# Table clearing split into pieces, with most of it moved from the setup phase into the edge-scatter phase, and a new early schedule of adds

A Trainium2 kernel in raw Bass, reviewed for correctness before it was run.

## The reference

~~~python
import numpy as np
import jax
import jax.numpy as jnp
def _softmax(x, axis=-1):
    return jax.nn.softmax(x, axis=axis)
def _gelu(x):
    return jax.nn.gelu(x, approximate=True)
def _silu(x):
    return jax.nn.silu(x)
def _sigmoid(x):
    return jax.nn.sigmoid(x)
def _layernorm(x, axis=-1, eps=1e-05):
    m = jnp.mean(x, axis=axis, keepdims=True)
    v = jnp.var(x, axis=axis, keepdims=True)
    return (x - m) / jnp.sqrt(v + eps)
def _scatter_add(tgt, idx, src, axis=0):
    return tgt.at[idx].add(src)
def _segment_sum(src, seg, n):
    return jax.ops.segment_sum(src, seg, n)
kernel_name = 'mk_gnn_resnorm_d2_gnn_r8_f06fcd'
def setup_inputs(seed: int=0):
    np.random.seed(seed)
    _w = jnp.asarray
    def _rec_inputs():
        import jax
        import jax.numpy as jnp
        _gk = jax.random.key(seed)
        x = -0.0003713 + 1 * jax.random.normal(jax.random.fold_in(_gk, 1), (12500, 128), jnp.float32)
        _s = jax.random.randint(jax.random.fold_in(_gk, 2), (100000,), 0, 12500, jnp.int32)
        _d = jax.random.randint(jax.random.fold_in(_gk, 3), (100000,), 0, 12500, jnp.int32)
        _loop = jnp.arange(12500, dtype=jnp.int32)
        src = jnp.concatenate([_s, _d, _loop])
        dst = jnp.concatenate([_d, _s, _loop])
        _o = jnp.argsort(dst, stable=True)
        src = src[_o]
        dst = dst[_o]
        edge_attr_128 = -8.16379e-05 + 0.999858 * jax.random.normal(jax.random.fold_in(_gk, 12), (212500, 128), jnp.float32)
        edge_weight = jax.random.uniform(jax.random.fold_in(_gk, 13), (212500,), jnp.float32, 0.0, 1)
        return (x, src, dst, edge_attr_128, edge_weight)
    x, src, dst, edge_attr_128, edge_weight = _rec_inputs()
    def _L0_gnn_setup():
        import jax, jax.numpy as jnp
        import numpy as np
        N_NODES = 12500
        key = jax.random.key(seed)
        k1, k2, k3, k4, k5 = jax.random.split(key, 5)
        E = 400000
        F_IN, F_OUT = (128, 128)
        x = jax.random.normal(k1, (N_NODES, F_IN), dtype=jnp.float32)
        row = jax.random.randint(k2, (E,), 0, N_NODES, dtype=jnp.int32)
        col = jax.random.randint(k3, (E,), 0, N_NODES, dtype=jnp.int32)
        edge_vals = jax.random.uniform(k4, (E,), dtype=jnp.float32)
        limit = float(np.sqrt(6.0 / (F_IN + F_OUT)))
        W = jax.random.uniform(k5, (F_IN, F_OUT), dtype=jnp.float32, minval=-limit, maxval=limit)
        b = jnp.zeros((F_OUT,), dtype=jnp.float32)
        return {'x': x, 'row': row, 'col': col, 'edge_vals': edge_vals, 'W': W, 'b': b}
    _L0_gnn_all = _L0_gnn_setup()
    _L0_gnn_in = {k: v for k, v in _L0_gnn_all.items() if k in ('W', 'b')}
    del _L0_gnn_all
    def _L1_gnn_setup():
        import jax, jax.numpy as jnp
        import numpy as np
        LN_EPS = 1e-05
        N, E, D = (6250, 100000, 128)
        H = 4 * D
        key = jax.random.key(seed)
        ks = jax.random.split(key, 8)
        h = jax.random.normal(ks[0], (N, D), dtype=jnp.float32)
        e_ij = jax.random.normal(ks[1], (E, D), dtype=jnp.float32)
        src = jax.random.randint(ks[2], (E,), 0, N, dtype=jnp.int32)
        dst = jax.random.randint(ks[3], (E,), 0, N, dtype=jnp.int32)
        W1 = jax.random.normal(ks[4], (D, H), dtype=jnp.float32) / np.sqrt(D)
        b1 = jnp.zeros((H,), dtype=jnp.float32)
        W2 = jax.random.normal(ks[5], (H, D), dtype=jnp.float32) / np.sqrt(H)
        b2 = jnp.zeros((D,), dtype=jnp.float32)
        gamma = jnp.ones((D,), dtype=jnp.float32)
        beta = jnp.zeros((D,), dtype=jnp.float32)
        return {'h': h, 'e_ij': e_ij, 'src': src, 'dst': dst, 'W1': W1, 'b1': b1, 'W2': W2, 'b2': b2, 'gamma': gamma, 'beta': beta}
    _L1_gnn_all = _L1_gnn_setup()
    _L1_gnn_in = {k: v for k, v in _L1_gnn_all.items() if k in ('W1', 'b1', 'W2', 'b2', 'gamma', 'beta')}
    del _L1_gnn_all
    return {'x': x, 'src': src, 'dst': dst, 'edge_attr_128': edge_attr_128, 'edge_weight': edge_weight, 'L0_gnn_W': _L0_gnn_in['W'], 'L0_gnn_b': _L0_gnn_in['b'], 'L1_gnn_W1': _L1_gnn_in['W1'], 'L1_gnn_b1': _L1_gnn_in['b1'], 'L1_gnn_W2': _L1_gnn_in['W2'], 'L1_gnn_b2': _L1_gnn_in['b2'], 'L1_gnn_gamma': _L1_gnn_in['gamma'], 'L1_gnn_beta': _L1_gnn_in['beta']}
def reference(x, src, dst, edge_attr_128, edge_weight, L0_gnn_W, L0_gnn_b, L1_gnn_W1, L1_gnn_b1, L1_gnn_W2, L1_gnn_b2, L1_gnn_gamma, L1_gnn_beta):
    import jax
    import jax.numpy as jnp
    def _L0_gnn_ref(x, row, col, edge_vals, W, b):
        import jax, jax.numpy as jnp
        import numpy as np
        N_NODES = 12500
        gathered = edge_vals[:, None] * x[col]
        ax = jax.ops.segment_sum(gathered, row, num_segments=N_NODES)
        return ax @ W + b
    def _L1_gnn_ref(h, e_ij, src, dst, W1, b1, W2, b2, gamma, beta):
        import jax, jax.numpy as jnp
        import numpy as np
        LN_EPS = 1e-05
        N = h.shape[0]
        neigh = jax.ops.segment_sum(h[src], dst, num_segments=N)
        u_edge = jax.ops.segment_sum(e_ij, dst, num_segments=N)
        u = neigh + u_edge
        hid = jax.nn.relu(u @ W1 + b1)
        out = hid @ W2 + b2 + h
        mean = jnp.mean(out, axis=-1, keepdims=True)
        var = jnp.var(out, axis=-1, keepdims=True)
        normed = (out - mean) * jax.lax.rsqrt(var + LN_EPS)
        return normed * gamma + beta
    x = _layernorm(x + _L0_gnn_ref(x, src, dst, edge_weight, L0_gnn_W, L0_gnn_b), axis=-1)
    x = _layernorm(x + _L1_gnn_ref(x, edge_attr_128, src, dst, L1_gnn_W1, L1_gnn_b1, L1_gnn_W2, L1_gnn_b2, L1_gnn_gamma, L1_gnn_beta), axis=-1)
    return x
_drawn_inputs = setup_inputs
def setup_inputs(seed=0):
    import zlib
    import numpy as np
    out = dict(_drawn_inputs(seed))
    spreads = {'L0_gnn_b': (0.0, 0.1),
     'L1_gnn_b1': (0.0, 0.767),
     'L1_gnn_b2': (0.0, 0.537),
     'L1_gnn_gamma': (1.0, 0.2),
     'L1_gnn_beta': (0.0, 0.1)}
    factors = {}
    for name, (base, spread) in spreads.items():
        noise = np.random.default_rng([zlib.crc32(name.encode()), seed]).standard_normal(out[name].shape)
        drawn = base * np.exp(spread * noise) if base else spread * noise
        out[name] = jnp.asarray(drawn.astype(out[name].dtype))
    for name, factor in factors.items():
        out[name] = (out[name] * factor).astype(out[name].dtype)
    return out
~~~

## The kernel before

This version passed the check below.

Parts that the change does not touch are left out, as marked.

~~~python
import concourse.bass as bass
from concourse import mybir
from contextlib import ExitStack
F32 = mybir.dt.float32
I32 = mybir.dt.int32
ALU = mybir.AluOpType
ACT = mybir.ActivationFunctionType
AX = mybir.AxisListType
P = 128
COLS = 8
GROUP = COLS * P
HALF = 4
WIN = 128
TABLES = 4
DEPTH = 4
EPS = 1e-5
EARLY = 8
def early_table(i):
    for k in range(1, TABLES):
        if i < 5 * k:
            return i % k
        i -= 5 * k
    return TABLES - 1 - i % TABLES
class Shapes:
    def __init__(self, x, edge_attr, w1):
        self.nodes, self.feat = x.shape
        self.edges = edge_attr.shape[0]
        self.hidden = w1.shape[1]
        assert self.feat == P and self.hidden % P == 0
        self.groups = 2 * -(-self.edges // (2 * GROUP))
        self.cols = self.groups * COLS
        self.pads = self.groups * GROUP - self.edges
        self.tail = self.edges - (self.groups - 1) * GROUP
        assert 0 < self.tail < GROUP
        self.rows = P * (-(-self.nodes // P) + 1)
        self.zero_repeats = next(n for n in range(10, 0, -1) if self.nodes % n == 0)
        self.spare_len = self.rows - self.nodes
        assert self.spare_len <= self.nodes // self.zero_repeats
        self.chunk = HALF * P
        self.chunks = -(-self.nodes // self.chunk)
        self.lag = self.groups // 2 - HALF * (self.chunks - 1)
        assert self.lag > 0
        assert self.chunks % DEPTH == 1
def allocator(nc, ctx, whole):
    sb = lambda name, shape, dt=F32: ctx.enter_context(nc.sbuf_tensor(name, shape, dt))
    ps = lambda name, shape: ctx.enter_context(nc.psum_tensor(name, shape, F32))
    sem = lambda name: whole.enter_context(nc.semaphore(name))
    return sb, ps, sem
class Kept:
    def __init__(self, nc, ctx, s):
        sb, _, self_sem = allocator(nc, ctx, ctx)
        self.whole = ctx
        self.ident = sb("ident", [P, P])
        self.ones = sb("ones", [P, P])
        self.earlier = sb("earlier", [P, P])
        self.iota = sb("iota", [P, P])
        self.spare = sb("spare", [P, 1])
        self.src_f = sb("src_f", [P, s.cols + 3 * HALF])
        self.dst_f = sb("dst_f", [P, s.cols])
        self.rel = sb("rel", [P, s.cols + 2 * HALF])
        self.weight = sb("weight", [P, s.cols])
        self.base = sb("base", [1, s.groups], I32)
        self.outside = sb("outside", [1, 1], I32)
        self.w = sb("w_sb", [P, P])
        self.b = sb("b_sb", [1, P])
        self.w1 = sb("w1_sb", [P, s.hidden])
        self.b1 = sb("b1_sb", [P, s.hidden // P])
        self.w2 = sb("w2_sb", [P, s.hidden // P, P])
        self.b2 = sb("b2_sb", [1, P])
        self.gamma = sb("gamma_sb", [1, P])
        self.beta = sb("beta_sb", [1, P])
        self.b_all = sb("b_all", [P, P])
        self.gamma_all = sb("gamma_all", [P, P])
        self.beta_all = sb("beta_all", [P, P])
        self.eps = sb("eps_sb", [P, 1])
        self.src_over = sb("src_over", [P, s.cols])
        self.zeros = sb("zeros_sb", [P, s.nodes // s.zero_repeats])
        self.turn = self_sem("turn")
        self.zeros_set = self_sem("zeros_set")
        self.cleared = [self_sem(f"cleared{t}") for t in range(TABLES)]
def passed(engine, kept):
    engine.sem_inc(kept.turn)
def spare_rows(s, table):
    return table[s.nodes:s.rows, :].rearrange("r f -> (r f)").rearrange("(p c) -> p c", p=P)
def prepare(nc, s, kept, src, dst, weight, w, b, w1, b1, w2, b2, gamma, beta, x1_rows, tables):
    with ExitStack() as ctx:
        sb, ps, sem = allocator(nc, ctx, kept.whole)
        src_i = sb("src_i", [P, s.cols], I32)
        dst_i = sb("dst_i", [P, s.cols], I32)
        base_f = sb("base_f", [1, s.groups])
        under = sb("under", [P, s.cols])
        over = sb("over", [P, s.cols])
        count = sb("count", [P, 1])
        ps_base = ps("ps_base", [P, 512])
        ps_count = ps("ps_count", [P, 512])
        ps_gamma = ps("ps_gamma", [P, 512])
        consts_set = sem("consts_set")
        masks_ready = sem("masks_ready")
        indices_loaded = sem("indices_loaded")
        weights_loaded = sem("weights_loaded")
        rows_zeroed = sem("rows_zeroed")
        floats_ready = sem("floats_ready")
        base_ready = sem("base_ready")
        base_spread = sem("base_spread")
        rel_ready = sem("rel_ready")
        marks_ready = sem("marks_ready")
        marks_joined = sem("marks_joined")
        count_ready = sem("count_ready")
        total_ready = sem("total_ready")
        least_ready = sem("least_ready")
        early_ready = sem("early_ready")
        least = sb("least", [1, s.groups])
        early = sb("early", [1, s.groups])
        early_count = sb("early_count", [1, 1])
        gamma_spread = sem("gamma_spread")
        finished = sem("finished")
        block = ctx.enter_context(nc.Block())
        @block.sync
        def _(sp):
            sp.dma_start(src_i[:], src).then_inc(indices_loaded, 16)
            sp.dma_start(dst_i[:], dst).then_inc(indices_loaded, 16)
            sp.dma_start(kept.weight[:], weight).then_inc(weights_loaded, 16)
            sp.wait_ge(weights_loaded, 16 * 9)
        @block.scalar
        def _(act):
            act.dma_start(kept.w[:], w).then_inc(weights_loaded, 16)
            act.dma_start(kept.w1[:], w1).then_inc(weights_loaded, 16)
            act.dma_start(kept.w2[:], w2.rearrange("(j p) f -> p j f", p=P)).then_inc(weights_loaded, 16)
            act.dma_start(kept.b1[:], b1).then_inc(weights_loaded, 16)
            for row, vector in ((kept.b, b), (kept.b2, b2), (kept.gamma, gamma), (kept.beta, beta)):
                act.dma_start(row[:], vector).then_inc(weights_loaded, 16)
            act.wait_ge(kept.zeros_set, 1)
            act.dma_start(spare_rows(s, x1_rows), kept.zeros[:, 0:s.spare_len]).then_inc(rows_zeroed, 16)
            for t, table in enumerate(tables):
                nodes = table[0:s.nodes, :].rearrange("r f -> (r f)").rearrange("(p r c) -> p r c", p=P, r=s.zero_repeats)
                act.dma_start(nodes, kept.zeros[:].unsqueeze(1).to_broadcast([P, s.zero_repeats, s.nodes // s.zero_repeats]))\
                   .then_inc(kept.cleared[t], 16)
            act.wait_ge(rows_zeroed, 16)
        @block.gpsimd
        def _(pool):
            pool.memset(kept.ident[:], 0.0).then_inc(consts_set, 1)
            pool.memset(kept.ones[:], 1.0).then_inc(consts_set, 1)
            pool.memset(kept.eps[:], EPS).then_inc(consts_set, 1)
            pool.wait_ge(consts_set, 3)
            pool.affine_select(out=kept.ident[:], in_=kept.ident[:], compare_op=ALU.not_equal, fill=1.0,
                               base=0, pattern=[[-1, P]], channel_multiplier=1).then_inc(masks_ready, 1)
            pool.affine_select(out=kept.earlier[:], in_=kept.ones[:], compare_op=ALU.is_gt, fill=0.0,
                               base=0, pattern=[[-1, P]], channel_multiplier=1).then_inc(masks_ready, 1)
            pool.iota(kept.iota[:], pattern=[[1, P]], base=0, channel_multiplier=0,
                      allow_small_or_imprecise_dtypes=True).then_inc(masks_ready, 1)
            pool.iota(least[:].rearrange("p (j u) -> p j u", u=2), pattern=[[P, s.groups // 2], [0, 2]],
                      base=P * (1 - s.lag), channel_multiplier=0,
                      allow_small_or_imprecise_dtypes=True).then_inc(least_ready, 1)
            pool.iota(kept.spare[:], pattern=[[1, 1]], base=s.nodes, channel_multiplier=1,
                      allow_small_or_imprecise_dtypes=True).then_inc(masks_ready, 1)
        @block.vector
        def _(dve):
            dve.memset(kept.zeros[:], 0.0).then_inc(kept.zeros_set, 1)
            dve.memset(kept.src_f[:, s.cols:], 0.0).then_inc(floats_ready, 1)
            dve.memset(kept.rel[:, s.cols:], 0.0).then_inc(floats_ready, 1)
            dve.wait_ge(indices_loaded, 32)
            dve.tensor_copy(kept.src_f[:, 0:s.cols], src_i[:]).then_inc(floats_ready, 1)
            dve.tensor_copy(kept.dst_f[:], dst_i[:]).then_inc(floats_ready, 1)
            dve.wait_ge(floats_ready, 4)
            firsts = kept.dst_f[0:1, :].rearrange("p (g k) -> p g k", k=COLS)[:, :, 0]
            dve.tensor_scalar(base_f[:], firsts, float(s.nodes - WIN), 0.0, ALU.min, ALU.max).then_inc(base_ready, 1)
            dve.wait_ge(base_ready, 1)
            dve.tensor_copy(kept.base[:], base_f[:]).then_inc(base_ready, 1)
            dve.wait_ge(base_spread, 1)
            dve.tensor_tensor(kept.rel[:, 0:s.cols].rearrange("p (g k) -> p g k", k=COLS),
                              kept.dst_f[:].rearrange("p (g k) -> p g k", k=COLS),
                              ps_base[:, 0:s.groups].unsqueeze(2).to_broadcast([P, s.groups, COLS]),
                              ALU.subtract).then_inc(rel_ready, 1)
            dve.wait_ge(rel_ready, 1)
# ... lines 175 to 206 left out
def load_edge_group(sp, s, edge_attr, out, g, loaded, lots_loaded):
    if not isinstance(g, int) or g < s.groups - 1:
        rows = edge_attr[bass.ds(g * GROUP, GROUP), :].rearrange("(p k) f -> p (k f)", p=P)
        sp.dma_start(out, rows).then_inc(loaded, 16)
        return
    whole, part = divmod(s.tail, COLS)
    used = part * s.feat
# ... lines 214 to 221 left out
    for to, rows in lots:
        sp.dma_start(to, rows).then_inc(lots_loaded, 16)
    sp.wait_ge(lots_loaded, 16 * len(lots))
    sp.sem_inc(loaded, 16)
def general_edges(nc, s, kept, name, rows_from, gather_at, limit, scatter_at, edge_attr, table):
    with ExitStack() as ctx:
        sb, ps, sem = allocator(nc, ctx, kept.whole)
        index = sb(f"{name}_index", [P, 1], I32)
# ... lines 230 to 258 left out
        def _(sp):
            if edge_attr is not None:
                with sp.Fori(0, s.groups - 1) as g:
                    load_edge_group(sp, s, edge_attr, attr[:], g, attr_loaded, lots_loaded)
                    sp.wait_ge(value_ready, g * COLS + COLS)
# ... lines 264 to 266 left out
        def _(pool):
            with pool.Fori(0, s.groups) as g:
                for k in range(COLS):
                    n = g * COLS + (k + 1)
# ... lines 271 to 276 left out
                    passed(pool, kept)
                    pool.indirect_dma_start(table, bass.IndirectOffsetOnAxis(target[:, 0:1], 0), summed[:], None,
                                            compute_op=ALU.add).then_inc(rows_added, 16)
                    pool.wait_ge(rows_added, n * 16)
                    passed(pool, kept)
        @block.vector
        def _(dve):
            with dve.Fori(0, s.groups) as g:
                if edge_attr is not None:
                    dve.wait_ge(attr_loaded, g * 16 + 16)
                    passed(dve, kept)
                for k in range(COLS):
                    n = g * COLS + (k + 1)
                    col = bass.ds(g * COLS + k, 1)
                    dve.tensor_scalar(index[:], gather_at[:, col], float(limit), None, ALU.min).then_inc(index_ready, 1)
                    dve.tensor_scalar(to[:], scatter_at[:, col], float(s.nodes), None, ALU.min).then_inc(to_ready, 1)
                    dve.wait_ge(at_spread, n)
                    dve.tensor_scalar(same[:], ps_at[:, 0:P], to[:], None, ALU.is_equal).then_inc(same_ready, 1)
# ... lines 295 to 311 left out
        def _(pe):
            with pe.Fori(0, s.groups) as g:
                for k in range(COLS):
                    n = g * COLS + (k + 1)
                    pe.wait_ge(to_ready, n)
                    pe.matmul(ps_at[:, 0:P], to[:].to_broadcast([P, P]), kept.ident[:], start=True, stop=True).then_inc(at_spread, 1)
                    pe.wait_ge(value_ready, n)
                    pe.matmul(ps_sum[:, 0:P], same[:], value[:], start=True, stop=True).then_inc(sum_ready, 1)
        @block.scalar
        def _(act):
            with act.Fori(0, s.groups) as g:
                for k in range(COLS):
                    n = g * COLS + (k + 1)
                    act.wait_ge(sum_ready, n)
                    act.activation(summed[:], ps_sum[:, 0:P], ACT.Copy).then_inc(summed_ready, 1)
def scatter_edges(nc, s, kept, x, tables):
    halves = 2 * s.groups
    with ExitStack() as ctx:
        sb, ps, sem = allocator(nc, ctx, kept.whole)
        window = sb("s_window", [P, 2, P])
        at = sb("s_at", [P, 2, HALF])
        hot = sb("s_hot", [P, 2, HALF, WIN])
        same = sb("s_same", [P, 2, HALF, P])
        repeat = sb("s_repeat", [P, HALF, P])
        repeats = sb("s_repeats", [P, HALF])
        back = sb("s_back", [P, HALF])
        target = sb("s_target", [P, 4, HALF], I32)
        mixed = sb("s_mixed", [P, 2, HALF, P])
        rows = sb("s_rows", [P, 4, HALF, P])
        iota = ps("s_iota", [P, WIN])
        ps_at = [ps(f"s_ps_at{i}", [P, HALF * P]) for i in range(2)]
        ps_mix = [ps(f"s_ps_mix{i}", [P, HALF * P]) for i in range(2)]
        ps_rows = [ps(f"s_ps_rows{i}", [P, HALF * P]) for i in range(2)]
        window_loaded = [sem(f"s_window_loaded{i}") for i in range(2)]
        at_ready = sem("s_at_ready")
        at_spread = sem("s_at_spread")
        hot_ready = sem("s_hot_ready")
        same_ready = sem("s_same_ready")
        iota_ready = sem("s_iota_ready")
        repeats_ready = sem("s_repeats_ready")
        back_ready = sem("s_back_ready")
        target_ready = sem("s_target_ready")
        mix_summed = sem("s_mix_summed")
        mixed_ready = sem("s_mixed_ready")
        rows_summed = sem("s_rows_summed")
        rows_ready = sem("s_rows_ready")
        turns = sem("s_turns")
        added = [sem(f"s_added{t}") for t in range(TABLES)]
        block = ctx.enter_context(nc.Block())
        def steps(engine, one):
            with engine.Fori(0, s.groups // 2) as j:
                for u in range(2):
                    for h in range(2):
                        one(j, u, h, j * 4 + (2 * u + h))
        @block.sync
        def _(sp):
            with sp.Fori(0, s.groups // 2) as j:
                for u in range(2):
                    sp.wait_ge(rows_summed, j * 4 + (2 * u + 2))
                    passed(sp, kept)
                    first = sp.value_load(kept.base[0:1, bass.ds(j * 2 + u, 1)], min_val=0, max_val=s.nodes - WIN)
                    sp.dma_start(window[:, u, :], x[bass.ds(first, WIN), :]).then_inc(window_loaded[u], 16)
        @block.tensor
        def _(pe):
            pe.sem_inc(mix_summed, 2)
            pe.sem_inc(rows_summed, 4)
            pe.sem_inc(at_spread, 1)
            def spread(n, i):
                pe.wait_ge(at_ready, n + 1)
                for t in range(HALF):
                    done = pe.matmul(ps_at[i][:, t * P:(t + 1) * P], at[:, i, t:t + 1].to_broadcast([P, P]),
                                     kept.ident[:], start=True, stop=True)
                done.then_inc(at_spread, 1)
            def one(j, u, h, n):
                pe.wait_ge(hot_ready, n * HALF + HALF)
                pe.wait_ge(same_ready, n + 2)
                for t in range(HALF):
                    done = pe.matmul(ps_mix[h][:, t * P:(t + 1) * P], hot[:, h, t, :], same[:, h, t, :],
                                     start=True, stop=True)
                done.then_inc(mix_summed, 1)
                spread(n + 1, 1 - h)
                if h == 0:
                    pe.wait_ge(window_loaded[u], j * 16 + 16)
                pe.wait_ge(rows_ready, n + 1)
                pe.wait_ge(mixed_ready, n + 1)
                for t in range(HALF):
                    done = pe.matmul(ps_rows[h][:, t * P:(t + 1) * P], mixed[:, h, t, :], window[:, u, :],
                                     start=True, stop=True)
                done.then_inc(rows_summed, 1)
            spread(0, 0)
            steps(pe, one)
        @block.vector
        def _(dve):
            dve.sem_inc(same_ready, 1)
            dve.tensor_copy(iota[:], kept.iota[:]).then_inc(iota_ready, 1)
            dve.wait_ge(iota_ready, 1)
            def one(j, u, h, n):
                q = 2 * u + h
                cols = bass.ds(n * HALF, HALF)
# ... lines 411 to 420 left out
                dve.tensor_tensor(same[:, h], ps_at[h][:].rearrange("p (t e) -> p t e", e=P),
                                  kept.src_f[:, cols].unsqueeze(2).to_broadcast([P, HALF, P]), ALU.is_equal).then_inc(same_ready, 1)
                dve.wait_ge(repeats_ready, n * HALF + HALF)
                dve.scalar_tensor_tensor(out=back[:], in0=repeats[:], scalar=1.0, in1=kept.src_over[:, cols],
                                         op0=ALU.min, op1=ALU.mult).then_inc(back_ready, 1)
                dve.wait_ge(turns, n * HALF + HALF)
                dve.wait_ge(back_ready, n + 1)
                dve.tensor_tensor(target[:, q], kept.src_f[:, cols], back[:], ALU.subtract).then_inc(target_ready, 1)
            steps(dve, one)
        @block.scalar
        def _(act):
            act.sem_inc(rows_ready, 2)
            def take(n, i):
                act.activation(at[:, i, :], kept.src_f[:, bass.ds(n * HALF, HALF)], ACT.Copy).then_inc(at_ready, 1)
            take(0, 0)
            def one(j, u, h, n):
                act.wait_ge(at_spread, n + 1)
                passed(act, kept)
                take(n + 1, 1 - h)
                act.wait_ge(rows_summed, n + 3)
                act.wait_ge(mix_summed, n + 3)
                act.activation(mixed[:, h], ps_mix[h][:].rearrange("p (t e) -> p t e", e=P), ACT.Copy).then_inc(mixed_ready, 1)
                act.wait_ge(rows_summed, n + 5)
                act.wait_ge(turns, n * HALF + HALF)
                act.activation(rows[:, 2 * u + h], ps_rows[h][:].rearrange("p (t f) -> p t f", f=P), ACT.Copy).then_inc(rows_ready, 1)
            steps(act, one)
        @block.gpsimd
        def _(pool):
            pool.sem_inc(turns, 3 * HALF)
            for t in range(TABLES):
                pool.dma_start(spare_rows(s, tables[t]), kept.zeros[:, 0:s.spare_len]).then_inc(added[t], 16)
            def add(q, tile, t):
                pool.indirect_dma_start(tables[t], bass.IndirectOffsetOnAxis(target[:, q, tile:tile + 1], 0), rows[:, q, tile, :],
                                        None, compute_op=ALU.add).then_inc(added[t], 16)
            adds = [1] * TABLES
            for n in range(EARLY):
                pool.wait_ge(rows_ready, n + 3)
                pool.wait_ge(target_ready, n + 1)
                for tile in range(HALF):
                    t = early_table(n * HALF + tile)
                    if adds[t] == 1:
                        pool.wait_ge(kept.cleared[t], 16)
                    pool.wait_ge(added[t], 16 * adds[t])
                    pool.sem_inc(turns, 1)
                    add(n % 4, tile, t)
                    adds[t] += 1
            with pool.Fori(EARLY // 4, s.groups // 2) as j:
                for q in range(4):
                    n = j * 4 + q
                    pool.wait_ge(rows_ready, n + 3)
                    passed(pool, kept)
                    pool.wait_ge(target_ready, n + 1)
                    passed(pool, kept)
                    for t in range(TABLES):
                        pool.wait_ge(added[t], n * 16 + 16 * (adds[t] - EARLY))
                        pool.sem_inc(turns, 1)
                        add(q, t, t)
            for t in range(TABLES):
                pool.wait_ge(added[t], 16 * (halves - EARLY + adds[t]))
def gather_edges(nc, s, kept, x1_rows, edge_attr, ut, x1_sb, out):
    J = s.hidden // P
    with ExitStack() as ctx:
        sb, ps, sem = allocator(nc, ctx, kept.whole)
        index = sb("r_index", [P, 4, HALF], I32)
        rows = sb("r_rows", [P, 4, HALF, P])
        attr = sb("r_attr", [P, 2, COLS * P])
        hot = sb("r_hot", [P, 4, HALF, WIN])
        ps_sum = [ps(f"r_ps_sum{i}", [P, HALF * P]) for i in range(2)]
        index_ready = sem("r_index_ready")
        rows_gathered = [sem(f"r_rows_gathered{i}") for i in range(4)]
        attr_loaded = [sem(f"r_attr_loaded{i}") for i in range(2)]
        lots_loaded = sem("r_lots_loaded")
        hot_ready = sem("r_hot_ready")
        used = sem("r_used")
        sums_cleared = sem("r_sums_cleared")
        sums_added = sem("r_sums_added")
        hid = sb("r_hid", [P, J, P])
        own_bank = ps("r_own_bank", [P, 4 * P])
        iota, unit = own_bank[:, 0:P], own_bank[:, P:2 * P]
        val = own_bank[:, 2 * P:4 * P].rearrange("p (k f) -> p k f", k=2)
        iota_ready = sem("r_iota_ready")
        y = sb("r_y", [P, P])
        stats = sb("r_stats", [P, 2, 6])
# ... lines 504 to 521 left out
        block = ctx.enter_context(nc.Block())
        def steps(engine, one, beside):
            def pair(j, block):
                for q in range(4):
                    one(j, q // 2, q % 2, j * 4 + q, (lambda: beside(q, *block)) if block else lambda: None)
            with engine.Fori(0, s.lag) as j:
                pair(j, None)
            with engine.Fori(s.lag, s.groups // 2) as j:
                i = j - s.lag
                pair(j, (i, i * P, i))
            left = -(-(s.nodes - (s.chunks - 1) * s.chunk) // P)
            for k in range(left):
                for q in range(4):
                    beside(q, s.groups // 2 - s.lag + k, s.nodes - (left - k) * P, s.chunks * HALF - left + k)
        @block.sync
        def _(sp):
            def load(g, u):
                sp.wait_ge(used, g * 2 + 2)
                passed(sp, kept)
                load_edge_group(sp, s, edge_attr, attr[:, u], g, attr_loaded[u], lots_loaded)
            with sp.Fori(0, s.groups // 2 - 1) as j:
                for u in range(2):
                    load(j * 2 + u, u)
# ... lines 545 to 547 left out
        def _(pool):
            with pool.Fori(0, s.groups // 2) as j:
                for q in range(4):
                    n = j * 4 + q
# ... lines 552 to 589 left out
        def _(act):
# ... lines 591 to 615 left out
            steps(act, one, beside)
            blocks = s.groups // 2 - s.lag + -(-(s.nodes - (s.chunks - 1) * s.chunk) // P)
            act.wait_ge(y_stored, 16 * blocks + 16)
        @block.vector
        def _(dve):
# ... lines 621 to 626 left out
            def one(j, u, h, n, beside):
# ... lines 628 to 630 left out
                if h == 1:
                    first = dve.value_load(kept.base[0:1, bass.ds(j * 2 + u, 1)], min_val=0, max_val=s.nodes - WIN)
                    into = ut[:, bass.ds(first, WIN)]
                    dve.wait_ge(sums_added, j * 2 + (u + 2))
# ... lines 635 to 674 left out
def first_norm(nc, s, kept, x, x1_sb, tables, x1_rows):
    T = len(tables)
    with ExitStack() as ctx:
        sb, ps, sem = allocator(nc, ctx, kept.whole)
        part = sb("part", [P, DEPTH, T, HALF, P])
# ... lines 680 to 701 left out
        block = ctx.enter_context(nc.Block())
        last = s.nodes - s.chunk
        def start(c):
            return last if isinstance(c, int) and c == s.chunks - 1 else c * s.chunk
        def rows(table, c):
            return table[bass.ds(start(c), s.chunk), :].rearrange("(t p) f -> p t f", p=P)
        def each(engine, ahead, one):
            ahead(0, 0)
            with engine.Fori(0, s.chunks // DEPTH) as j:
                for q in range(DEPTH):
                    ahead(j * DEPTH + (q + 1), (q + 1) % DEPTH)
# ... lines 713 to 715 left out
        def _(sp):
            def load_parts(c, q):
                for t in range(T):
                    sp.dma_start(part[:, q, t], rows(tables[t], c)).then_inc(part_loaded[q], 16)
            def load_x(c, q):
                sp.dma_start(xin[:, q], rows(x, c)).then_inc(xin_loaded[q], 16)
# ... lines 722 to 738 left out
            if s.chunks > 2 * DEPTH:
                with sp.Fori(1, s.chunks // DEPTH - 1) as j:
                    for q in range(DEPTH):
                        step(j * DEPTH + (q + 1 - DEPTH), (q + 1) % DEPTH)
# ... lines 743 to 806 left out
        def _(pool):
            def add_bias(c, q):
                pool.wait_ge(xin_loaded[q], (c - q) * (16 // DEPTH) + 16)
                passed(pool, kept)
                pool.tensor_tensor(xin[:, q], xin[:, q], kept.b_all[:].unsqueeze(1).to_broadcast([P, HALF, P]), ALU.add).then_inc(biased, 1)
            add_bias(0, 0)
            with pool.Fori(0, s.chunks // DEPTH) as j:
                for q in range(DEPTH):
                    add_bias(j * DEPTH + (q + 1), (q + 1) % DEPTH)
def perceptron(nc, s, kept, ut, x1_sb, out):
    J = s.hidden // P
    with ExitStack() as ctx:
        sb, ps, sem = allocator(nc, ctx, kept.whole)
        hid = sb("hid", [P, J, s.chunk])
# ... lines 821 to 844 left out
        def start(c):
            return s.nodes - s.chunk if isinstance(c, int) and c == s.chunks - 1 else c * s.chunk
        def each(engine, one):
            with engine.Fori(0, s.chunks // 2) as j:
                one(j * 2, 0)
                one(j * 2 + 1, 1)
# ... lines 851 to 879 left out
        def _(dve):
# ... lines 881 to 894 left out
            def one(c, u):
# ... lines 896 to 901 left out
                dve.wait_ge(normed, c * HALF + HALF)
                dve.tensor_tensor(g[:], g[:], kept.gamma_all[:].unsqueeze(1).to_broadcast([P, HALF, P]), ALU.mult).then_inc(scaled, 1)
                dve.wait_ge(scaled, c + 1)
                dve.tensor_tensor(g[:], g[:], kept.beta_all[:].unsqueeze(1).to_broadcast([P, HALF, P]), ALU.add).then_inc(shifted, 1)
                dve.wait_ge(shifted, c + 1)
                dve.tensor_tensor(h[:], g[:], own, ALU.add).then_inc(joined, 1)
# ... lines 908 to 929 left out
def transposed_sums(nc, s, kept, u_table, ut):
    with ExitStack() as ctx:
        sb, ps, sem = allocator(nc, ctx, kept.whole)
        rows = sb("u_rows", [P, HALF, P])
        ps_t = ps("ps_ut", [P, s.chunk])
        rows_loaded = sem("u_rows_loaded")
        turned = sem("u_turned")
        copied = sem("u_copied")
        block = ctx.enter_context(nc.Block())
        def start(c):
            return s.nodes - s.chunk if isinstance(c, int) else c * s.chunk
        def each(engine, one):
            with engine.Fori(0, s.chunks - 1) as c:
                one(c)
            one(s.chunks - 1)
        @block.sync
        def _(sp):
            def one(c):
                sp.dma_start(rows[:], u_table[bass.ds(start(c), s.chunk), :].rearrange("(t p) f -> p t f", p=P)).then_inc(rows_loaded, 16)
                sp.wait_ge(copied, c + 1)
                passed(sp, kept)
            each(sp, one)
        @block.tensor
        def _(pe):
            def one(c):
                pe.wait_ge(rows_loaded, c * 16 + 16)
                for t in range(HALF):
                    done = pe.matmul(ps_t[:, t * P:(t + 1) * P], rows[:, t, :], kept.ident[:], start=True, stop=True)
                done.then_inc(turned, 1)
            each(pe, one)
        @block.vector
        def _(dve):
            def one(c):
                dve.wait_ge(turned, c + 1)
                passed(dve, kept)
                dve.tensor_copy(ut[:, bass.ds(start(c), s.chunk)], ps_t[:]).then_inc(copied, 1)
            each(dve, one)
            dve.wait_ge(copied, s.chunks)
def zero_spare_rows(nc, s, kept, tables):
    with ExitStack() as ctx:
        sb, ps, sem = allocator(nc, ctx, kept.whole)
        spare_zeroed = sem("spare_zeroed")
        block = ctx.enter_context(nc.Block())
        @block.sync
        def _(sp):
            for table in tables:
                sp.dma_start(spare_rows(s, table), kept.zeros[:, 0:s.spare_len]).then_inc(spare_zeroed, 16)
            sp.wait_ge(spare_zeroed, 16 * len(tables))
            for t in range(len(tables)):
                sp.wait_ge(kept.cleared[t], 16)
def zero_tables(nc, s, kept, name, tables):
    with ExitStack() as ctx:
        sb, ps, sem = allocator(nc, ctx, kept.whole)
        zeros = sb(f"{name}_zeros", [P, s.rows])
        zeros_set = sem(f"{name}_zeros_set")
        zeroed = sem(f"{name}_zeroed")
        block = ctx.enter_context(nc.Block())
        @block.vector
        def _(dve):
            dve.memset(zeros[:], 0.0).then_inc(zeros_set, 1)
        @block.sync
        def _(sp):
            sp.wait_ge(zeros_set, 1)
            for table in tables:
                sp.dma_start(table.rearrange("(p c) f -> p (c f)", p=P), zeros[:]).then_inc(zeroed, 16)
            sp.wait_ge(zeroed, 16 * len(tables))
def gnn(nc, x, src, dst, edge_attr, weight, w, b, w1, b1, w2, b2, gamma, beta, out):
    s = Shapes(x, edge_attr, w1)
    scratch = lambda name: nc.dram_tensor(name, (s.rows, s.feat), F32, kind="Internal").ap()
    tables = [scratch(f"ax_part{t}") for t in range(TABLES)]
    x1_rows, u_table = scratch("x1_rows"), scratch("u_table")
    with ExitStack() as ctx:
        kept = Kept(nc, ctx, s)
        prepare(nc, s, kept, src, dst, weight, w, b, w1, b1, w2, b2, gamma, beta, x1_rows, tables)
        outside = lambda: nc.values_load(kept.outside[0:1, 0:1], min_val=0, max_val=s.edges)
        with nc.If(outside() > 0):
            zero_spare_rows(nc, s, kept, tables)
            general_edges(nc, s, kept, "g0", x, kept.dst_f, s.nodes - 1, kept.src_f, None, tables[0])
        with nc.Else():
            scatter_edges(nc, s, kept, x, tables)
        x1_sb = ctx.enter_context(nc.sbuf_tensor("x1_sb", [P, s.chunks * HALF, P], F32))
        first_norm(nc, s, kept, x, x1_sb, tables, x1_rows)
        ut = ctx.enter_context(nc.sbuf_tensor("ut", [P, s.nodes], F32))
        with nc.If(outside() > 0):
            zero_tables(nc, s, kept, "z1", [u_table])
            general_edges(nc, s, kept, "g1", x1_rows, kept.src_f, s.nodes, kept.dst_f, edge_attr, u_table)
            transposed_sums(nc, s, kept, u_table, ut)
            perceptron(nc, s, kept, ut, x1_sb, out)
        with nc.Else():
            gather_edges(nc, s, kept, x1_rows, edge_attr, ut, x1_sb, out)
def kernel(**inputs):
    import numpy as np
    import concourse.bacc as bacc
    from concourse.bass_utils import run_bass_kernel_spmd
    n, e = inputs["x"].shape[0], inputs["src"].shape[0]
    groups = 2 * -(-e // (2 * GROUP))
    def columns(a, pad):
        full = np.full(groups * GROUP, pad, np.asarray(a).dtype)
        full[:e] = a
        return np.ascontiguousarray(full.reshape(groups, P, COLS).transpose(1, 0, 2).reshape(P, groups * COLS))
    arrays = {
        "x": np.asarray(inputs["x"]),
        "src": columns(inputs["src"], n),
        "dst": columns(inputs["dst"], 2 * n),
        "edge_attr": np.asarray(inputs["edge_attr_128"]),
        "weight": columns(inputs["edge_weight"], 0),
        "w": np.asarray(inputs["L0_gnn_W"]),
        "b": np.asarray(inputs["L0_gnn_b"]).reshape(1, -1),
        "w1": np.asarray(inputs["L1_gnn_W1"]),
        "b1": np.ascontiguousarray(np.asarray(inputs["L1_gnn_b1"]).reshape(-1, P).T),
        "w2": np.asarray(inputs["L1_gnn_W2"]),
        "b2": np.asarray(inputs["L1_gnn_b2"]).reshape(1, -1),
        "gamma": np.asarray(inputs["L1_gnn_gamma"]).reshape(1, -1),
# ... lines 1043 to 1045 left out
    aps = [nc.dram_tensor(f"{k}_dram", a.shape, mybir.dt.from_np(a.dtype), kind="ExternalInput").ap()
           for k, a in arrays.items()]
    y = nc.dram_tensor("y_dram", arrays["x"].shape, F32, kind="ExternalOutput").ap()
    gnn(nc, *aps, y)
    result = run_bass_kernel_spmd(nc, [{f"{k}_dram": a for k, a in arrays.items()}], core_ids=[0])
    return result.results[0]["y_dram"]
~~~

## The change

The four partial-sum tables in DRAM are no longer cleared by one DMA each, all issued during setup. Table 0 is cleared in ten pieces during setup. The sync queue clears tables 1 to 3 piece by piece during the scatter, with about three pieces under way at a time so that window loads are not stuck behind a long clear. The first sixteen adds use only the tables that are ready first, and the rotation over all four starts once table 3 is clear.

~~~diff
--- before.py
+++ after.py
@@ -13,15 +13,16 @@
 WIN = 128
 TABLES = 4
 DEPTH = 4
 EPS = 1e-5
-EARLY = 8
+UNDER_WAY = 3
+EARLY = 4
 def early_table(i):
-    for k in range(1, TABLES):
-        if i < 5 * k:
+    for k in range(1, TABLES - 1):
+        if i < 3 * k:
             return i % k
-        i -= 5 * k
-    return TABLES - 1 - i % TABLES
+        i -= 3 * k
+    return i % (TABLES - 1)
 class Shapes:
     def __init__(self, x, edge_attr, w1):
         self.nodes, self.feat = x.shape
         self.edges = edge_attr.shape[0]
@@ -32,11 +33,11 @@
         self.pads = self.groups * GROUP - self.edges
         self.tail = self.edges - (self.groups - 1) * GROUP
         assert 0 < self.tail < GROUP
         self.rows = P * (-(-self.nodes // P) + 1)
-        self.zero_repeats = next(n for n in range(10, 0, -1) if self.nodes % n == 0)
+        self.pieces = next(n for n in range(10, 0, -1) if self.nodes % n == 0)
         self.spare_len = self.rows - self.nodes
-        assert self.spare_len <= self.nodes // self.zero_repeats
+        assert self.spare_len <= self.nodes // self.pieces
         self.chunk = HALF * P
         self.chunks = -(-self.nodes // self.chunk)
         self.lag = self.groups // 2 - HALF * (self.chunks - 1)
         assert self.lag > 0
@@ -73,16 +74,19 @@
         self.gamma_all = sb("gamma_all", [P, P])
         self.beta_all = sb("beta_all", [P, P])
         self.eps = sb("eps_sb", [P, 1])
         self.src_over = sb("src_over", [P, s.cols])
-        self.zeros = sb("zeros_sb", [P, s.nodes // s.zero_repeats])
+        self.zeros = sb("zeros_sb", [P, s.nodes // s.pieces])
         self.turn = self_sem("turn")
         self.zeros_set = self_sem("zeros_set")
         self.cleared = [self_sem(f"cleared{t}") for t in range(TABLES)]
 def passed(engine, kept):
     engine.sem_inc(kept.turn)
 def spare_rows(s, table):
     return table[s.nodes:s.rows, :].rearrange("r f -> (r f)").rearrange("(p c) -> p c", p=P)
+def clear_piece(engine, s, kept, tables, t, piece):
+    nodes = tables[t][0:s.nodes, :].rearrange("r f -> (r f)").rearrange("(p r c) -> p r c", p=P, r=s.pieces)
+    engine.dma_start(nodes[:, piece, :], kept.zeros[:]).then_inc(kept.cleared[t], 16)
 def prepare(nc, s, kept, src, dst, weight, w, b, w1, b1, w2, b2, gamma, beta, x1_rows, tables):
     with ExitStack() as ctx:
         sb, ps, sem = allocator(nc, ctx, kept.whole)
         src_i = sb("src_i", [P, s.cols], I32)
@@ -130,12 +134,10 @@
             for row, vector in ((kept.b, b), (kept.b2, b2), (kept.gamma, gamma), (kept.beta, beta)):
                 act.dma_start(row[:], vector).then_inc(weights_loaded, 16)
             act.wait_ge(kept.zeros_set, 1)
             act.dma_start(spare_rows(s, x1_rows), kept.zeros[:, 0:s.spare_len]).then_inc(rows_zeroed, 16)
-            for t, table in enumerate(tables):
-                nodes = table[0:s.nodes, :].rearrange("r f -> (r f)").rearrange("(p r c) -> p r c", p=P, r=s.zero_repeats)
-                act.dma_start(nodes, kept.zeros[:].unsqueeze(1).to_broadcast([P, s.zero_repeats, s.nodes // s.zero_repeats]))\
-                   .then_inc(kept.cleared[t], 16)
+            for piece in range(s.pieces):
+                clear_piece(act, s, kept, tables, 0, piece)
             act.wait_ge(rows_zeroed, 16)
         @block.gpsimd
         def _(pool):
             pool.memset(kept.ident[:], 0.0).then_inc(consts_set, 1)
@@ -364,14 +366,28 @@
                     for h in range(2):
                         one(j, u, h, j * 4 + (2 * u + h))
         @block.sync
         def _(sp):
-            with sp.Fori(0, s.groups // 2) as j:
+            def load_windows(j):
                 for u in range(2):
                     sp.wait_ge(rows_summed, j * 4 + (2 * u + 2))
                     passed(sp, kept)
                     first = sp.value_load(kept.base[0:1, bass.ds(j * 2 + u, 1)], min_val=0, max_val=s.nodes - WIN)
                     sp.dma_start(window[:, u, :], x[bass.ds(first, WIN), :]).then_inc(window_loaded[u], 16)
+            def clear(t, piece):
+                if piece >= UNDER_WAY:
+                    sp.wait_ge(kept.cleared[t], 16 * (piece - UNDER_WAY + 1))
+                elif t > 1:
+                    sp.wait_ge(kept.cleared[t - 1], 16 * (s.pieces - UNDER_WAY + piece + 1))
+                clear_piece(sp, s, kept, tables, t, piece)
+            load_windows(0)
+            for t in range(1, TABLES):
+                for piece in range(s.pieces):
+                    clear(t, piece)
+                    if (t, piece) == (1, 1):
+                        load_windows(1)
+            with sp.Fori(2, s.groups // 2) as j:
+                load_windows(j)
         @block.tensor
         def _(pe):
             pe.sem_inc(mix_summed, 2)
             pe.sem_inc(rows_summed, 4)
@@ -458,13 +474,14 @@
                 pool.wait_ge(target_ready, n + 1)
                 for tile in range(HALF):
                     t = early_table(n * HALF + tile)
                     if adds[t] == 1:
-                        pool.wait_ge(kept.cleared[t], 16)
+                        pool.wait_ge(kept.cleared[t], 16 * s.pieces)
                     pool.wait_ge(added[t], 16 * adds[t])
                     pool.sem_inc(turns, 1)
                     add(n % 4, tile, t)
                     adds[t] += 1
+            pool.wait_ge(kept.cleared[TABLES - 1], 16 * s.pieces)
             with pool.Fori(EARLY // 4, s.groups // 2) as j:
                 for q in range(4):
                     n = j * 4 + q
                     pool.wait_ge(rows_ready, n + 3)
@@ -964,20 +981,23 @@
                 passed(dve, kept)
                 dve.tensor_copy(ut[:, bass.ds(start(c), s.chunk)], ps_t[:]).then_inc(copied, 1)
             each(dve, one)
             dve.wait_ge(copied, s.chunks)
-def zero_spare_rows(nc, s, kept, tables):
+def clear_tables(nc, s, kept, tables):
     with ExitStack() as ctx:
         sb, ps, sem = allocator(nc, ctx, kept.whole)
         spare_zeroed = sem("spare_zeroed")
         block = ctx.enter_context(nc.Block())
         @block.sync
         def _(sp):
             for table in tables:
                 sp.dma_start(spare_rows(s, table), kept.zeros[:, 0:s.spare_len]).then_inc(spare_zeroed, 16)
+            for t in range(1, len(tables)):
+                for piece in range(s.pieces):
+                    clear_piece(sp, s, kept, tables, t, piece)
             sp.wait_ge(spare_zeroed, 16 * len(tables))
             for t in range(len(tables)):
-                sp.wait_ge(kept.cleared[t], 16)
+                sp.wait_ge(kept.cleared[t], 16 * s.pieces)
 def zero_tables(nc, s, kept, name, tables):
     with ExitStack() as ctx:
         sb, ps, sem = allocator(nc, ctx, kept.whole)
         zeros = sb(f"{name}_zeros", [P, s.rows])
@@ -1002,9 +1022,9 @@
         kept = Kept(nc, ctx, s)
         prepare(nc, s, kept, src, dst, weight, w, b, w1, b1, w2, b2, gamma, beta, x1_rows, tables)
         outside = lambda: nc.values_load(kept.outside[0:1, 0:1], min_val=0, max_val=s.edges)
         with nc.If(outside() > 0):
-            zero_spare_rows(nc, s, kept, tables)
+            clear_tables(nc, s, kept, tables)
             general_edges(nc, s, kept, "g0", x, kept.dst_f, s.nodes - 1, kept.src_f, None, tables[0])
         with nc.Else():
             scatter_edges(nc, s, kept, x, tables)
         x1_sb = ctx.enter_context(nc.sbuf_tensor("x1_sb", [P, s.chunks * HALF, P], F32))
~~~

## The check

The check is the build for the chip, then a run in the instruction-level simulator with its race detector on. The run must end, and the outputs must be finite and agree with the reference within bounds. The ways it can end:

A. it passes
B. a data race: two accesses to the same memory (SBUF, PSUM or DRAM) that nothing orders, a PSUM bank conflict among them
C. a semaphore race: a wait that different increments can meet, or an increment or clear that is not ordered with a wait and can change what the wait sees
D. deadlock or hang: instructions wait on each other for ever, whether the build finds the cycle, the simulator stops, or the run times out
E. NaN or inf turns up in an output or on the way
F. wrong values: finite, but they differ from the reference by more than the check allows
G. a read of memory that was never written or still holds another tile's data, or an access out of bounds
H. the build refuses the kernel: no space, an operand or instruction that the hardware rules do not allow, or a check of the builder such as low-precision accumulation
I. the chip stops the program with an error

## The review, before the run

Sizes: 12500 nodes, 212500 edges, 208 groups, 416 halves, `pieces` = 10, `zeros` [128, 1250], `spare_len` = 172. Ten pieces of 128 × 1250 floats are exactly 12500 × 128, so every node row is zeroed once. Spare rows come from a separate DMA to disjoint rows.

**Clear against add.** Pool waits `16 * s.pieces` = 160 on `cleared[t]` before its first add to tables 0, 1 and 2, and on `cleared[TABLES - 1]` before the main loop. 160 is the full total of ten DMAs, so each clear is ordered before any add. The spare-row DMA is covered by `added[t]` ≥ 16. `clear_tables` also waits for the total. Safe.

**Early schedule.** `early_table` gives 0 0 0 0 | 1 0 1 0 | 1 0 1 2 | 0 1 2 0, so `adds` ends as [10, 6, 3, 1]. At n = 4 the main wait `n * 16 + 16 * (adds[t] - EARLY)` gives 160, 96, 48 and 16, which match. The final wait `halves - EARLY + adds[t]` matches too.

**Reuse of `rows` and `target`.** With 12 preset turns, writing the slot for step n needs all of pool's turns through step n-3. The adds of step n-4 are then finished only if each table used in that step has another turn by the end of step n-3.
- Step 0's last add to table 0, index 3, is followed at index 5.
- Step 1's last adds, 6 and 7, are followed at 8 and 9.
- Step 2's table 0, 1 and 2 adds are followed at 12, 13 and 14.
- Step 3's last adds are followed at 16, 17 and 18.

Safe.

**Deadlock.** Sync blocks in `load_windows(1)` until `rows_summed` reaches 8, which is PE steps 0 to 3. Those need `rows_ready` ≥ 4 and DVE and ACT steps whose `turns` waits reach at most 12, all preset. None of it waits on tables 1 to 3. The later clears wait only on earlier clears. Early pool work needs steps 0 to 3 only, and PE step 4 needs the windows of j = 1, already issued. No cycle.

**Windows.** `window_loaded[u]` still has one DMA in flight. The next load waits on `rows_summed`, which follows PE's wait on that semaphore. Trips 0, 1 and 2 to 103 cover every pair.

**Throttle on `cleared[t]`: the place that deserves the least trust.** Sync issues pieces 0, 1 and 2 of table 1, each adding 16 to the same semaphore. Before piece 3 it runs `sp.wait_ge(kept.cleared[t], 16 * (piece - UNDER_WAY + 1))`, which is a wait for 16 with 48 outstanding. The carry to the next table is the same: `16 * (s.pieces - UNDER_WAY + piece + 1)` is 128 for piece 0 while pieces 7, 8 and 9 may all be in flight.

The Trainium skill's DMA page says that a DMA's 16 is made of increments from engines that finish independently, that completion is not FIFO per issuing engine, and that two DMAs in flight on one semaphore can fill each other's count. A count of 16 may therefore be part of piece 0, part of piece 1 and part of piece 2. Different increments can meet this wait.

No data hangs on the throttle, since the pieces are disjoint and pool waits for the total. Values would come out right. A detector that checks semaphores as well as memory can still refuse the wait.

The rest of the kernel avoids this pattern. `window_loaded`, `attr_loaded`, `rows_gathered` and `part_loaded` have one semaphore per slot, and `added[t]` is waited in full before the next add. Where several DMAs share a semaphore (`weights_loaded`, `indices_loaded`), the visible waits are for the total. The only doubt is whether the detector treats DMAs of one queue as ordered.

**Other checks.** `zeros` is written in setup and only read afterwards. No SBUF, PSUM or semaphore is added. The sums are only divided differently among tables, so numerics do not matter here.

Chances: A 0.32, B 0.05, C 0.54, D 0.03, E 0.01, F 0.01, G 0.01, H 0.02, I 0.01.

Forecast: C

## The result

The version failed with a semaphore race.

~~~text
SemaphoreRace: SP (I-805) waits for semaphore $103 cleared1 >= 16, which can be met by SP (I-769) (incremented it to 16) and also by SP (I-803) (incremented it to 48): on hardware the wait may pass after either.
~~~

## The repair

A later version passed the same check. Against the failing version:

~~~diff
--- before.py
+++ after.py
@@ -72,26 +72,38 @@
         self.beta = sb("beta_sb", [1, P])
         self.b_all = sb("b_all", [P, P])
         self.gamma_all = sb("gamma_all", [P, P])
         self.beta_all = sb("beta_all", [P, P])
         self.eps = sb("eps_sb", [P, 1])
         self.src_over = sb("src_over", [P, s.cols])
         self.zeros = sb("zeros_sb", [P, s.nodes // s.pieces])
         self.turn = self_sem("turn")
         self.zeros_set = self_sem("zeros_set")
-        self.cleared = [self_sem(f"cleared{t}") for t in range(TABLES)]
+        self.first_cleared = self_sem("first_cleared")
+        self.others_cleared = [self_sem(f"others_cleared{i}") for i in range(UNDER_WAY)]
 def passed(engine, kept):
     engine.sem_inc(kept.turn)
 def spare_rows(s, table):
     return table[s.nodes:s.rows, :].rearrange("r f -> (r f)").rearrange("(p c) -> p c", p=P)
-def clear_piece(engine, s, kept, tables, t, piece):
+def clear_piece(engine, s, kept, tables, t, piece, done):
     nodes = tables[t][0:s.nodes, :].rearrange("r f -> (r f)").rearrange("(p r c) -> p r c", p=P, r=s.pieces)
-    engine.dma_start(nodes[:, piece, :], kept.zeros[:]).then_inc(kept.cleared[t], 16)
+    engine.dma_start(nodes[:, piece, :], kept.zeros[:]).then_inc(done, 16)
+def clear_others(engine, s, kept, tables, t, piece):
+    turn, slot = divmod((t - 1) * s.pieces + piece, UNDER_WAY)
+    if turn:
+        engine.wait_ge(kept.others_cleared[slot], 16 * turn)
+    clear_piece(engine, s, kept, tables, t, piece, kept.others_cleared[slot])
+def wait_cleared(engine, s, kept, t):
+    if t == 0:
+        engine.wait_ge(kept.first_cleared, 16 * s.pieces)
+        return
+    for slot in range(UNDER_WAY):
+        engine.wait_ge(kept.others_cleared[slot], 16 * -(-(t * s.pieces - slot) // UNDER_WAY))
 def prepare(nc, s, kept, src, dst, weight, w, b, w1, b1, w2, b2, gamma, beta, x1_rows, tables):
     with ExitStack() as ctx:
         sb, ps, sem = allocator(nc, ctx, kept.whole)
         src_i = sb("src_i", [P, s.cols], I32)
         dst_i = sb("dst_i", [P, s.cols], I32)
         base_f = sb("base_f", [1, s.groups])
         under = sb("under", [P, s.cols])
         over = sb("over", [P, s.cols])
         count = sb("count", [P, 1])
@@ -130,19 +142,19 @@
             act.dma_start(kept.w[:], w).then_inc(weights_loaded, 16)
             act.dma_start(kept.w1[:], w1).then_inc(weights_loaded, 16)
             act.dma_start(kept.w2[:], w2.rearrange("(j p) f -> p j f", p=P)).then_inc(weights_loaded, 16)
             act.dma_start(kept.b1[:], b1).then_inc(weights_loaded, 16)
             for row, vector in ((kept.b, b), (kept.b2, b2), (kept.gamma, gamma), (kept.beta, beta)):
                 act.dma_start(row[:], vector).then_inc(weights_loaded, 16)
             act.wait_ge(kept.zeros_set, 1)
             act.dma_start(spare_rows(s, x1_rows), kept.zeros[:, 0:s.spare_len]).then_inc(rows_zeroed, 16)
             for piece in range(s.pieces):
-                clear_piece(act, s, kept, tables, 0, piece)
+                clear_piece(act, s, kept, tables, 0, piece, kept.first_cleared)
             act.wait_ge(rows_zeroed, 16)
         @block.gpsimd
         def _(pool):
             pool.memset(kept.ident[:], 0.0).then_inc(consts_set, 1)
             pool.memset(kept.ones[:], 1.0).then_inc(consts_set, 1)
             pool.memset(kept.eps[:], EPS).then_inc(consts_set, 1)
             pool.wait_ge(consts_set, 3)
             pool.affine_select(out=kept.ident[:], in_=kept.ident[:], compare_op=ALU.not_equal, fill=1.0,
                                base=0, pattern=[[-1, P]], channel_multiplier=1).then_inc(masks_ready, 1)
@@ -367,28 +379,22 @@
                         one(j, u, h, j * 4 + (2 * u + h))
         @block.sync
         def _(sp):
             def load_windows(j):
                 for u in range(2):
                     sp.wait_ge(rows_summed, j * 4 + (2 * u + 2))
                     passed(sp, kept)
                     first = sp.value_load(kept.base[0:1, bass.ds(j * 2 + u, 1)], min_val=0, max_val=s.nodes - WIN)
                     sp.dma_start(window[:, u, :], x[bass.ds(first, WIN), :]).then_inc(window_loaded[u], 16)
-            def clear(t, piece):
-                if piece >= UNDER_WAY:
-                    sp.wait_ge(kept.cleared[t], 16 * (piece - UNDER_WAY + 1))
-                elif t > 1:
-                    sp.wait_ge(kept.cleared[t - 1], 16 * (s.pieces - UNDER_WAY + piece + 1))
-                clear_piece(sp, s, kept, tables, t, piece)
             load_windows(0)
             for t in range(1, TABLES):
                 for piece in range(s.pieces):
-                    clear(t, piece)
+                    clear_others(sp, s, kept, tables, t, piece)
                     if (t, piece) == (1, 1):
                         load_windows(1)
             with sp.Fori(2, s.groups // 2) as j:
                 load_windows(j)
         @block.tensor
         def _(pe):
             pe.sem_inc(mix_summed, 2)
             pe.sem_inc(rows_summed, 4)
             pe.sem_inc(at_spread, 1)
@@ -469,24 +475,24 @@
                 pool.indirect_dma_start(tables[t], bass.IndirectOffsetOnAxis(target[:, q, tile:tile + 1], 0), rows[:, q, tile, :],
                                         None, compute_op=ALU.add).then_inc(added[t], 16)
             adds = [1] * TABLES
             for n in range(EARLY):
                 pool.wait_ge(rows_ready, n + 3)
                 pool.wait_ge(target_ready, n + 1)
                 for tile in range(HALF):
                     t = early_table(n * HALF + tile)
                     if adds[t] == 1:
-                        pool.wait_ge(kept.cleared[t], 16 * s.pieces)
+                        wait_cleared(pool, s, kept, t)
                     pool.wait_ge(added[t], 16 * adds[t])
                     pool.sem_inc(turns, 1)
                     add(n % 4, tile, t)
                     adds[t] += 1
-            pool.wait_ge(kept.cleared[TABLES - 1], 16 * s.pieces)
+            wait_cleared(pool, s, kept, TABLES - 1)
             with pool.Fori(EARLY // 4, s.groups // 2) as j:
                 for q in range(4):
                     n = j * 4 + q
                     pool.wait_ge(rows_ready, n + 3)
                     passed(pool, kept)
                     pool.wait_ge(target_ready, n + 1)
                     passed(pool, kept)
                     for t in range(TABLES):
                         pool.wait_ge(added[t], n * 16 + 16 * (adds[t] - EARLY))
@@ -987,22 +993,22 @@
         sb, ps, sem = allocator(nc, ctx, kept.whole)
         spare_zeroed = sem("spare_zeroed")
         block = ctx.enter_context(nc.Block())
         @block.sync
         def _(sp):
             for table in tables:
                 sp.dma_start(spare_rows(s, table), kept.zeros[:, 0:s.spare_len]).then_inc(spare_zeroed, 16)
             for t in range(1, len(tables)):
                 for piece in range(s.pieces):
-                    clear_piece(sp, s, kept, tables, t, piece)
+                    clear_others(sp, s, kept, tables, t, piece)
             sp.wait_ge(spare_zeroed, 16 * len(tables))
             for t in range(len(tables)):
-                sp.wait_ge(kept.cleared[t], 16 * s.pieces)
+                wait_cleared(sp, s, kept, t)
 def zero_tables(nc, s, kept, name, tables):
     with ExitStack() as ctx:
         sb, ps, sem = allocator(nc, ctx, kept.whole)
         zeros = sb(f"{name}_zeros", [P, s.rows])
         zeros_set = sem(f"{name}_zeros_set")
         zeroed = sem(f"{name}_zeroed")
         block = ctx.enter_context(nc.Block())
         @block.vector
         def _(dve):
~~~

## Why

**The fault.** The sync engine clears tables 1 to 3 in ten DMAs per table. Every piece of a table posts to one semaphore: `engine.dma_start(nodes[:, piece, :], kept.zeros[:]).then_inc(kept.cleared[t], 16)`. The limit on DMAs under way then waits for part of that count:

`sp.wait_ge(kept.cleared[t], 16 * (piece - UNDER_WAY + 1))`

**The message.** For semaphore `cleared1` this line yields 16 only at piece 3 of table 1, and no other wait on `cleared1` is for 16. So I-805 is the wait before piece 3. Pieces 0, 1 and 2 have been issued by then with no wait on `cleared1` between them, so 48 is outstanding. The increments are 16 each, so in issue order "to 16" is piece 0 and "to 48" is piece 2.

The line means "piece 0 has landed". Nothing orders piece 2's increment behind that wait, so the count can reach 16 with its help, and the checker rejects the wait.

**How far it spreads.** The same shape holds at every piece from 3 to 9, ending at 112 awaited with 144 issued. The branch `elif t > 1` repeats it for pieces 0 and 1 of tables 2 and 3, which wait for 128 and 144 of 160. Its wait at piece 2 is for the full 160 and is sound. The run stopped at the first of these waits, so the others are shown by arithmetic only.

**The repair.** It numbers the thirty pieces in one sequence and gives each of three slots its own semaphore: `turn, slot = divmod((t - 1) * s.pieces + piece, UNDER_WAY)`. Before a slot is used again, `engine.wait_ge(kept.others_cleared[slot], 16 * turn)` asks for everything issued on that slot so far. One DMA at most is then in flight per semaphore, and each threshold can be met in one way only.

`wait_cleared` converts "table t is clear" into the new counts:
- Table 1 needs 4, 3 and 3 pieces on slots 0, 1 and 2, which is 10.
- Table 2 needs 7, 7 and 6, which is 20.
- Table 3 needs 10, 10 and 10, which is 30.

Later pieces share these semaphores, but the fifth DMA on slot 0 is issued only after that slot reaches 64. Pool's wait for 64 is therefore unambiguous too.

This is a cure. The throttle now means what it says, three pieces remain under way, and the number of semaphores stays at four.

**Lines that do not carry the cure.** `first_cleared` is the old `cleared[0]` renamed: ten DMAs in flight, waited for only at 160, which was already sound. `clear_tables` also waited only for totals and had to follow the new counts. `EARLY`, `early_table` and the order of the window loads are unchanged in the version that passed.

**Not settled.** A smaller edit, `UNDER_WAY = 1`, would make each throttle wait equal to the full count issued on that semaphore. It should also remove the race, at the price of one clear at a time (not run). The message does not say why it names the increment to 48 and not the one to 32.

## On a chip

The ambiguity is real on a chip: the Trainium skill's page "DMA: Bandwidth & Descriptors" says a DMA's 16 is posted by engines that finish independently, so two DMAs in flight on one semaphore can fill each other's count. By the code, wrong values should not follow, because the pieces are disjoint and pool waits for `16 * s.pieces` before its first add to each table. Only the limit on DMAs under way would become loose; no chip run is shown.

## The review in hindsight

The review was right, and it named the very wait that the tool reported. The deciding step was to put numbers into the throttle, "a wait for 16 with 48 outstanding", and to set it beside the rule that DMAs on one semaphore can fill each other's count. It also found the carry to the next table, which the run never reached.

Separating the throttle from pool's waits for the total kept it from forecasting a data race or wrong values, since no data depends on the throttle. It left one doubt, "whether the detector treats DMAs of one queue as ordered", and gave C only 0.54. The message settles that doubt for this wait: I-769 and I-803 are both on SP, and the checker still held them able to meet it.

Its closed suspicions about the early schedule, slot reuse, windows and deadlock are supported by the later version, which passed with the add schedule, the turns and the window loads unchanged; the waits on the clears, which the deadlock argument also covers, were rewritten there.

## What to carry to other kernels

When one long DMA is split into pieces and a limit is put on how many are under way, compare each wait's threshold with the count that can be issued on that semaphore before the threshold is reached. If more can be issued by then than is awaited, the wait does not say which DMA landed. Give each in-flight slot its own semaphore and wait for its full count before the slot is used again, or wait only for the full total issued. When counts move to per-slot semaphores, recompute every consumer's threshold slot by slot and check that the counts add up to the number of pieces.
